# A change to a kernel

A Trainium2 kernel in Tile. Each change is traced through the code before it is run; then its result is given, and at the end why.

## The inputs

From the reference program:

~~~python
kernel_name = 'mk_xattn_seq_d4_seqx_r4_7b808c'
~~~

The reference program's inputs, by name, type and shape:

~~~text
x: float32 [8, 256, 512]
ctx_2048: float32 [8, 256, 512]
mask_1x1xSxS2_fc1: float32 [1, 1, 256, 256]
mask_Bx1xSxS2_ff1: float32 [8, 1, 256, 256]
L0_xattn_Wqkv0: float32 [3072, 256]
L0_xattn_Wqkv1: float32 [3072, 256]
L0_xattn_Winj0: float32 [3072, 256]
L0_xattn_Winj1: float32 [3072, 256]
L0_xattn_Wo: float32 [256, 1024]
L0_xattn_bo: float32 [256]
L0_xattn_r_w_bias: float32 [16, 64]
L1_xattn_ln1_w: float32 [512]
L1_xattn_ln1_b: float32 [512]
L1_xattn_ln2_w: float32 [512]
L1_xattn_ln2_b: float32 [512]
L1_xattn_maa_x: float32 [512]
L1_xattn_maa_w: float32 [512]
L1_xattn_maa_k: float32 [512]
L1_xattn_maa_v: float32 [512]
L1_xattn_maa_r: float32 [512]
L1_xattn_maa_g: float32 [512]
L1_xattn_maa_w1: float32 [512, 160]
L1_xattn_maa_w2: float32 [5, 32, 512]
L1_xattn_time_decay: float32 [512]
L1_xattn_decay_w1: float32 [512, 64]
L1_xattn_decay_w2: float32 [64, 512]
L1_xattn_faaaa: float32 [32, 16, 1]
L1_xattn_Wr: float32 [512, 512]
L1_xattn_Wk: float32 [512, 512]
L1_xattn_Wv: float32 [512, 512]
L1_xattn_Wg: float32 [512, 512]
L1_xattn_Wo: float32 [512, 512]
L1_xattn_gn_w: float32 [512]
L1_xattn_gn_b: float32 [512]
L1_xattn_fmaa_k: float32 [512]
L1_xattn_fmaa_r: float32 [512]
L1_xattn_fWk: float32 [512, 512]
L1_xattn_fWr: float32 [512, 512]
L1_xattn_fWv: float32 [512, 512]
L2_xattn_ln1_s: float32 [512]
L2_xattn_ln1_b: float32 [512]
L2_xattn_w_qkv: float32 [512, 1536]
L2_xattn_b_qkv: float32 [1536]
L2_xattn_w_ao: float32 [512, 512]
L2_xattn_b_ao: float32 [512]
L2_xattn_ln2_s: float32 [512]
L2_xattn_ln2_b: float32 [512]
L2_xattn_w_q: float32 [512, 512]
L2_xattn_b_q: float32 [512]
L2_xattn_w_kv: float32 [512, 1024]
L2_xattn_b_kv: float32 [1024]
L2_xattn_w_co: float32 [512, 512]
L2_xattn_b_co: float32 [512]
L2_xattn_ln3_s: float32 [512]
L2_xattn_ln3_b: float32 [512]
L2_xattn_w1: float32 [512, 2048]
L2_xattn_b1: float32 [2048]
L2_xattn_w2: float32 [2048, 512]
L2_xattn_b2: float32 [512]
L3_xattn_theta_w: float32 [128, 256]
L3_xattn_theta_b: float32 [128]
L3_xattn_phi_w: float32 [128, 256]
L3_xattn_phi_b: float32 [128]
L3_xattn_g_w: float32 [128, 256]
L3_xattn_g_b: float32 [128]
L3_xattn_w_w: float32 [256, 128]
L3_xattn_w_b: float32 [256]
L3_xattn_bn_gamma: float32 [256]
L3_xattn_bn_beta: float32 [256]
L3_xattn_bn_mean: float32 [256]
L3_xattn_bn_var: float32 [256]
~~~

## The kernel

This version passes the check below. Parts that the changes do not touch are left out, as marked.

~~~python
from contextlib import ExitStack
import numpy as np
import concourse.bass as bass
import concourse.tile as tile
from concourse import mybir
from concourse._compat import with_exitstack
from concourse.masks import make_identity
F32 = mybir.dt.float32
AF = mybir.ActivationFunctionType
ALU = mybir.AluOpType
AX = mybir.AxisListType
PSUM = bass.MemoryType.PSUM
# ... lines 13 to 76 left out
class Filler:
    def __init__(self):
        self.at = {}
    def put(self, slot, fn):
        self.at.setdefault(slot, []).append(fn)
# ... lines 82 to 85 left out
        for at in sorted(k for k in self.at if k <= slot):
            self.run(at)
def stage_l0(g, pools):
    nc, tc, I = g.nc, g.tc, g.I
    X = {}
    DH, NP, L = 64, 8, D
# ... lines 92 to 118 left out
    def qk_first(b, pr, t):
        zb, u = X[b], us[b]
        pp = ps.tile([P, L], F32, tag="mm", name="qkp", bufs=4)
        for ch in range(2):
            c = slice(ch * 256, ch * 256 + 256)
            for i, src in enumerate((zb, u)):
# ... lines 125 to 135 left out
    def act_sums(b):
# ... lines 137 to 153 left out
        acts[b] = dict(enumerate(
# ... lines 155 to 182 left out
    def load_sums(kind, b, i, n):
        t = sums_tile(kind, b, i, n)
        tc.keep_in_program_order(nc.sync.dma_start(out=t, in_=sd[kind, i][:, n]))
        if n:
            (a11, a12, _, a22), view, of = parts(kind, b, i)
            (s1, s2), (s3, s4) = map(view, combos[kind, b, i])
            combos[kind, b, i] = dict(enumerate(map(of, (a11, a12, s4, a22, s1, s2, s3)), 1))
# ... lines 190 to 197 left out
    def weight_sums2(kind, b, i):
# ... lines 199 to 203 left out
        combos[kind, b, i] = dict(enumerate(map(of, (a11, a12, s4, a22, s1, s2, s3)), 1))
# ... lines 205 to 259 left out
    def scores(b, un, it):
        ic = slice(it * 64, (it + 1) * 64)
        sp = ps.tile([P, 2, L], F32, tag="s", name="sp", bufs=2)
        for h in range(2):
            r = slice(h * DH, (h + 1) * DH)
            for a in range(2):
                nc.tensor.matmul(
                    sp[a * 64 : (a + 1) * 64, h, :], lhsT=qs[b, 2 * un + a][r, ic],
                    rhs=ks[b, 2 * un + a][r, :], start=True, stop=True,
# ... lines 269 to 271 left out
        maxs.append((sp, nmax, (b, un, it)))
# ... lines 273 to 294 left out
    def turn():
        pe, (b, un, it) = probs.pop(0)
        if it == 0:
            pts[b, un] = wk.tile([P, 8, 2, L], F32, tag="pt", name="pt", bufs=1)
        nc.vector.transpose(pts[b, un][:, it], pe)
# ... lines 300 to 309 left out
    def load_v(b, un):
        vr = vrs[b, un] = wk.tile([P, 16, P], F32, tag="vr", name="vr", bufs=1)
        for r in range(4):
            tc.keep_in_program_order(nc.sync.dma_start(
                out=vr[32 * r : 32 * r + 32],
                in_=vd[b, un // 2][un % 2 * 2 + r // 2].rearrange("(k n) c -> k n c", n=16),
            ))
    def values(b, un):
        pt, vr = pts.pop((b, un)), vrs.pop((b, un))
# ... lines 319 to 323 left out
                    nc.tensor.matmul(
                        av[r][h * DH : (h + 1) * DH], lhsT=vr[rows_, kb, h * DH : (h + 1) * DH],
                        rhs=pt[rows_, :, h, 32 * kb : 32 * kb + 32], start=(kb == 0), stop=(kb == 15),
                    )
        for a in range(2):
            avs[b, 2 * un + a] = wk.tile([P, L], F32, tag="av_sb", name="av_sb", bufs=6)
        for r in range(4):
            nc.scalar.copy(avs[b, 2 * un + r // 2].rearrange("p (i r q) -> p r i q", i=8, r=2)[:, r % 2], av[r])
    def load_wo(part):
        w = g.wpool.tile([P, 4, S], F32, tag="w", name="wo")
        wo.append(w)
        tc.keep_in_program_order(nc.sync.dma_start(
            out=w, in_=I["WoT"].rearrange("(n k p) o -> n p k o", n=2, p=P)[part]
        ))
    wo = []
    def out_proj(b, n):
        part, mt, c, zb = n // 4, n % 4 // 2, slice(256 * (n % 2), 256 * (n % 2) + 256), X[b]
        op = ps.tile([P, 256], F32, tag="mm", name="op", bufs=4)
        for p in range(4 * part, 4 * part + 4):
            nc.tensor.matmul(
                op, lhsT=wo[0][:, p % 4, mt * P : (mt + 1) * P], rhs=avs[b, p][:, c],
                start=p % 4 == 0, stop=p % 4 == 3,
            )
        if n % 4 == 3:
            wo.pop()
        if part:
            nc.vector.tensor_tensor(zb[:, mt, c], op, zb[:, mt, c], ALU.add)
        else:
            nc.vector.scalar_tensor_tensor(
                zb[:, mt, c], op, g.pv("bo", mt), zb[:, mt, c], ALU.add, ALU.add
            )
    rows = {}
    def norm_sum(b):
        zb = X[b]
        rows[b] = wk.tile([P, L], F32, tag="rs", name="zs", bufs=2)
        nc.gpsimd.tensor_tensor(rows[b], zb[:, 0, :], zb[:, 1, :], ALU.add)
    def norm_mean(b):
        zb = X[b]
        mp = ps.tile([P, L], F32, tag="mm", name="mp", bufs=4)
        nc.tensor.matmul(mp, lhsT=ones, rhs=rows.pop(b), start=True, stop=True)
        sq = [wk.tile([P, L], F32, tag="rs", name="sq", bufs=2) for _ in range(ST)]
        for k in range(ST):
            nc.vector.tensor_tensor(zb[:, k, :], zb[:, k, :], mp, ALU.subtract)
            nc.gpsimd.tensor_tensor(sq[k], zb[:, k, :], zb[:, k, :], ALU.mult)
        nc.gpsimd.tensor_tensor(sq[0], sq[0], sq[1], ALU.add)
        rows[b] = sq[0]
    def norm_var(b):
        zb = X[b]
        vp = ps.tile([P, L], F32, tag="mm", name="vp", bufs=4)
        nc.tensor.matmul(vp, lhsT=ones, rhs=rows.pop(b), start=True, stop=True)
        rs = wk.tile([P, L], F32, tag="rs", name="rs", bufs=2)
        nc.scalar.activation(rs, vp, AF.Ln, bias=g.eps)
        nc.scalar.activation(rs, rs, AF.Exp, scale=-0.5)
        rows[b] = rs
    def norm_scale(b, k):
        nc.gpsimd.tensor_tensor(X[b][:, k, :], X[b][:, k, :], rows[b], ALU.mult)
    def store(b):
        g.x1[b] = g.dram([P, ST, D], f"x1_{b}")
        nc.sync.dma_start(out=g.x1[b], in_=X.pop(b))
    fill = Filler()
    LEAD = 5.2
    def put_group(at, *of):
        if first_use(*of):
            if of not in raw:
                fill.put(at - LEAD, lambda: load_w(*of))
            fill.put(at - 2 + 0.45, lambda: weight_sums(*of))
            fill.put(at - 1 + 0.45, lambda: weight_sums2(*of))
            fill.put(at - 0.55, store_sums)
            fill.put(at + 0.45, store_sums)
        else:
            for n in range(2):
                fill.put(at + n - LEAD, lambda n=n: load_w(*of, (n,)))
                fill.put(at + n - LEAD, lambda n=n: load_sums(*of, n))
        fill.put(at + 0.3, lambda: group(*of))
        fill.put(at + 1.3, lambda: group2(*of))
    for b in range(B):
        s = 3 * NP * b
        if b:
            fill.put(s - 16.8, lambda b=b: load_u(b))
            steps = act_sums(b)
# ... lines 404 to 415 stand in the diff
            fill.put(s + at, lambda part=part: load_wo(part))
        e = s + 3 * NP
        fill.put(e + 0.45, lambda b=b: norm_sum(b))
        fill.put(e + 1.6, lambda b=b: norm_mean(b))
        fill.put(e + 3.45, lambda b=b: norm_var(b))
        for k in range(ST):
            fill.put(e + (4.48, 6.48)[k], lambda b=b, k=k: norm_scale(b, k))
        fill.put(e + 6.9, lambda b=b: store(b))
    for n in range(12):
        fill.put(13.4 + 1.5 * n, g.middle.load_const)
    fill.put(36.4, g.middle.scale_consts)
    fill.put(48.4, lambda: g.middle.early(sm, ps))
    for n, at in enumerate((114, 116, 117, 119, 119, 121, 123, 124, 125, 126, 127)):
        fill.put(1.5 * at + 0.9, lambda n=n: g.middle.fill.until(n - 30))
    every = [(b, un) for b in range(B) for un in range(NP // 2)]
    qk_first(0, 0, 0)
    qk_first(0, 0, 1)
    raw.pop(("qk", 0, 0))
    list(act_sums(0))
    for n in range(-1, len(every)):
        nxt, t = every[n + 1] if n + 1 < len(every) else None, 6 * n
        if n >= 0:
            exp()
            norm()
            norm2()
            turn()
        fill.until(t + 1.5)
        if nxt:
            for it in range(2):
                scores(*nxt, it)
                exp()
            norm()
        if n >= 0:
            values(*every[n])
        if nxt:
            norm2()
            norm()
            norm2()
            scores(*nxt, 2)
            exp()
            turn()
            turn()
        fill.until(t + 2.2)
        for step, its in ((2, (3,)), (3, (4, 5)), (4, (6,)), (5, (7,))):
            if nxt:
                norm()
            fill.until(t + step + 0.5)
            for it in its if nxt else ():
                norm2()
                scores(*nxt, it)
                turn()
                if it == 4:
                    exp()
                    norm()
            fill.until(t + step + 0.95)
            if nxt and its != (7,):
                exp()
    fill.put(193, lambda: g.middle.fill.until(-10))
    fill.until(999)
MCONST = {
    "maa_w1": (CT, 160), "maa_w2p": (D,), "maa_w2g": (D,), "decay_w1": (CT, 64), "decay_w2": (D,),
    "s0": (B, CT, 2, 8),
    "bones": (P,), "bmean": (P,), "cmean": (P,),
    "esel": (4, P), "gsel": (4, 32),
    "bfa": (CT, P),
}
NMB, NMC = (
    sum(int(np.prod(s)) for n, s in MCONST.items() if (list(MCONST).index(n) < 5) == first)
    for first in (True, False)
)
class Middle:
    def __init__(self, tc, g, cp, wpool):
        self.tc, self.g, self.cp, self.wpool = tc, g, cp, wpool
        self.consts = self.load_consts()
    def load_const(self):
        next(self.consts, None)
    def load_consts(self):
        tc, g, cp = self.tc, self.g, self.cp
        nc, I = g.nc, g.I
        self.c, at = {}, 0
# ... lines 496 to 530 left out
    def plan(self):
# ... lines 532 to 576 left out
        def lora(b):
            xf = t_.pop(("xxx", b))
            tp = mm("tp")
            for j, (lo, m) in enumerate(((0, P), (P, 32))):
# ... lines 581 to 962 left out
        after = [
            (19.5, out_proj, 0), (19.8, out_proj, 1),
            (21, cm_norm), (21.6, cm_normed), (21.9, cm_norm_T), (22, cm_mix),
            ((23.4, 25.4, 24.4), cm_k, 0), ((24.3, 25.6, 24.6), cm_k, 1),
            ((23.7, 28.4, 26.4), cm_r, 0), ((26.2, 28.6, 26.6), cm_r, 1),
            ((27.2, 30.4, 28.4), cm_v, 0), ((28.5, 30.6, 28.6), cm_v, 1), ((29.6, 31.6, 29.6), store),
# ... lines 969 to 974 left out
        fill = self.fill = Filler()
        for b in range(B):
            for at, fn, *args in steps + after:
                fill.put(when(b, at), lambda b=b, fn=fn, args=args: fn(b, *args))
        A0 = 8 * B
        for i in range(len(runs)):
# ... lines 981 to 984 left out
            ):
                fill.put(A0 + CT * i + at, lambda i=i, fn=fn, args=args: fn(i, *args))
        runs.append(("m_", 0))
        for at, fn in ((-6.1, at_fetch), (-5.6, at_norm), (-4.9, at_normed), (-4.3, at_norm_T)):
            fill.put(A0 + CT * (2 * B) + at, lambda fn=fn: fn(2 * B))
        fill.put(58, at_consts)
        fill.put(70, at_consts2)
# ... lines 992 to 1009 left out
        for lo, hi, fn in spans:
# ... lines 1011 to 1013 left out
            fill.put(at + 0.01, fn)
            free.append(hi)
        def loop(psums):
# ... lines 1017 to 1020 left out
            for n, at in enumerate(every):
# ... lines 1022 to 1037 left out
            for n, at in enumerate(every):
# ... lines 1039 to 1054 left out
def stage_mlp(g, wk, sm, ps, ln0, l3):
# ... lines 1056 to 1071 left out
    def right_sums(t, b11, b12, b21, b22):
# ... lines 1073 to 1077 left out
        return dict(enumerate((b11, b21, b22, t4, t1, t2, t3), 1))
    def left_sums(t, a11, a12, a21, a22):
# ... lines 1080 to 1084 left out
        return dict(enumerate((a11, a12, s4, a22, s1, s2, s3), 1))
# ... lines 1086 to 1103 left out
    def first(b, q, *ns):
        bank, w, a = mm("proj"), w1s[b, q], acts[b]
        for i, n in enumerate(ns):
# ... lines 1107 to 1140 left out
    def first_plain(b, q):
        c = q % 2 * S
        banks = [mm("proj") for _ in range(2)]
        for half, bank in enumerate(banks):
# ... lines 1145 to 1149 left out
    def inner(b, q, x_lo, x_hi, lo, hi):
        for half, (x, t) in enumerate(((x_lo, lo), (x_hi, hi))):
# ... lines 1152 to 1182 left out
    for n, (b, q) in enumerate(every):
# ... lines 1184 to 1288 left out
def fused_layers(ctx: ExitStack, tc: tile.TileContext, I, out):
# ... lines 1290 to 1335 left out
    for n, (w, b) in enumerate(((1, 0), (1, 2), (2, 0), (2, 2), (1, 1), (1, 3), (2, 1), (2, 3))):
# ... lines 1337 to 1428 left out
~~~

## The check

Each version is built for the chip and then run in the instruction-level simulator with its race detector on. The run must end, and the outputs must be finite and agree with the reference within bounds. A version can fail by a data race, a semaphore race, a deadlock, NaN or inf, wrong values, a read of memory that it has not written, or a refusal by the build. The simulator fills memory that was never written with NaN and refuses most reads of bytes that still belong to an earlier tile. Tile gives a tile its slot at its first write; tiles of one tag take their slots in the order in which the code first writes them, while other ready work may be reordered; a deadlock over slots is found when the kernel is built.

## Change 1, to the kernel above

~~~diff
--- before.py
+++ after.py
@@ -404,12 +404,12 @@
             for at in (-14.5, -14.5, -13.5, -13.5, -13.4, -13.4, -12.8, -12.8, -12.8):
                 fill.put(s + at, lambda steps=steps: next(steps))
             put_group(s - 12, "qk", b, 0)
-        for i, at in enumerate((-8, -6, 0, 6)):
+        for i, at in enumerate((-8, -4, 0, 6)):
             put_group(s + at, "v", b, i)
-        for i, at in enumerate((-10, -4, -2, 2, 4, 8, 10), 1):
+        for i, at in enumerate((-10, -6, -2, 2, 4, 8, 10), 1):
             put_group(s + at, "qk", b, i)
         for un in range(NP // 2):
-            fill.put(s + 6 * un - (3.4 if b or un else 2.4), lambda b=b, un=un: load_v(b, un))
+            fill.put(s + 6 * un - (3.4 if un else 2.4), lambda b=b, un=un: load_v(b, un))
         for n, at in enumerate((12.1, 13.1, 14.1, 15.1, 20.6, 21.6, 22.6, 23.6)):
             fill.put(s + at, lambda b=b, n=n: out_proj(b, n))
         for part, at in enumerate((6.9, 15.4)):
~~~

### Trace

1. The diff by hunks.
   - `v` group 1 of each batch moves from slot `s-6` to `s-4`. It touches the `w` loads, PSUM `mm`, `combos["v", b, 1]` and DRAM `vd`.
   - `qk` group 2 moves from `s-4` to `s-6`. It touches the same kinds of buffers, plus `qs`/`ks` pair 2.
   - `load_v(b, 0)` for b>0 moves from `s-3.4` to `s-2.4`. It touches `vr` (bufs=1) and reads `vd[b, 0]`. Batch 0 already used -2.4, and un>0 keeps 3.4.

2. Group slots. The old order is qk1 -10, v0 -8, v1 -6, qk2 -4, qk3 -2, v2 0, qk4 2, qk5 4, v3 6, qk6 8, qk7 10. The new order is qk1 -10, v0 -8, qk2 -6, v1 -4, qk3 -2, and the rest as before. The set of slots is the same, with none doubled and none empty. Every helper is placed relative to `at`, so two neighbours trade places whole. Within one group the loads at `at - LEAD`, sums at `at - 1.55` and `at - 0.55`, `group` at `at+0.3` and `group2` at `at+1.3` keep their order. Because `first_use(*of)` is called over all v groups and then all qk groups as before, the call order does not change.

3. Is `vd[b, 0]` complete before the load reads it? `load_v` reads `vd[b, un // 2][un % 2 * 2 + r // 2]`, so un 0 and 1 read half 0, and un 2 and 3 read half 1. Half 1 is first read at `s+12-3.4 = s+8.6`, after v3's `group2` at s+7.3. That fits v0 and v1 making half 0, though the body that writes `vd` is left out. With v1 at -4, `group` is at s-3.7 and `group2` at s-2.7. Left at -3.4, the load would have been traced before `group2`. The new `s-2.4` comes after it by 0.3 of a slot, with s=24: 21.3, then 21.6. For b=0 it is -2.7, then -2.4. `sorted(k for k in self.at if k <= slot)` runs them in that order even inside one `until`. Tracing order is enough for Tile to see the read after the write and put a semaphore on it.

4. Does `vr` arrive before its use? For n=4b, t=s, `values(b, 0)` comes after `fill.until(s + 1.5)`, and -2.4 is well below that. For b=0, `until(-6+2.5)` = -3.5, then `until(-3.05)`, then `until(-2.5)`, `until(-2.05)` traces the load. The `values` call comes at n=0, so `vrs.pop((0, 0))` finds its key.

5. Can the single `vr` slot stall? Its previous tile (b-1, 3) is read by `values` at n=4b-1, after `until(s-4.5)`. The new load is traced at s-2.4, later than that read, and the next load of `vr` is at s+2.6, after `values(b, 0)` at s+1.5. The load sits on sync with `keep_in_program_order`. It waits for v1's result, whose weights load at s-9.2, earlier in that order. The later loads, such as s-1.2, are not needed for v1, so no cycle closes.

6. Are `qs`/`ks` written before `scores`, and do the slots hold? Scores (b,1) run at n=4b, from s+1.5, and need pairs 2 and 3. Pair 2 now ends at s-4.7 and pair 3 at s-0.7. Scores (b,0) need pairs 0 and 1, done by s-8.7, and run from s-4.5.
   The early pair 2 could need one more slot, and the tags' bufs are left out. The last scores of (b-1, 3), n=4b-2, t=s-12, come between `until(s-6.5)` and `until(s-6.05)`, so pairs 6 and 7 are finished when qk2 starts at s-5.7. Live then are 0, 1 and 2. The passing schedule already holds four: at s-9.7 pairs 6 and 7 are still read while 0 is held and 1 is being made. Three fits the capacity that demand shows.

7. Weight tiles. Could a separate tag for qk or v weights run short? New qk spacing is -10, -6, -2 against the old -10, -4, -2, and v spacing is -8, -4, 0 against -8, -6, 0. The qk2 load at s-11.2 comes while qk1 is held until s-8.7, the 2-slot overlap of a load lead of 5.2. The closest old spacing, 2, was tighter than 4. In a shared tag the allocation slots are the same for b>0, and only two adjacent users swap. First-use batch 0 also loads qk2 at -11.2, before its sums at -7.55. The allocating helpers are left out.

8. Inputs of the groups. `load_u` at s-16.8 and the `act_sums` steps up to s-12.8 precede both moved groups. Any release after the last use sits with qk7 or v3, which do not move. The fills between -6.7 and -2.7 keep their own slots, and `out_proj` (b-1, 4..7) at s-3.4 to s-0.4 touches `mm`, whose tiles are each consumed in the same call.

9. Weighing. The riskiest new access is the read of `vd[b, 0]` at s-2.4, only 0.3 after v1's `group2`. It is closed by `fill.put(at + 1.3, lambda: group2(*of))`, giving s-2.7, together with the sorted run. The remaining doubt is in left-out tag counts and in where `vd` is stored. No printed line leads to a fault, so the forecast is a pass.

Verdict before the run: it passes the check (chance of passing: 86 in 100).

### Result

The version passed the check. It also gave the right result on a Trainium2 chip.

## Why change 1 passed

A near version produced NaN or inf:

~~~text
NonfiniteError: v1_0_1889 has 32768 nan elements, 50%
~~~

From that version to this one:

~~~diff
--- before.py
+++ after.py
@@ -410,5 +410,5 @@
             put_group(s + at, "qk", b, i)
         for un in range(NP // 2):
-            fill.put(s + 6 * un - (3.4 if b or un else 2.4), lambda b=b, un=un: load_v(b, un))
+            fill.put(s + 6 * un - (3.4 if un else 2.4), lambda b=b, un=un: load_v(b, un))
         for n, at in enumerate((12.1, 13.1, 14.1, 15.1, 20.6, 21.6, 22.6, 23.6)):
             fill.put(s + at, lambda b=b, n=n: out_proj(b, n))
~~~

The easiest place to break was the order in which `load_v(b, 0)` and v group 1's `group2` are traced. `put_group(s + at, "v", b, i)` with `at` = -4 puts `group2` at s-2.7, through `fill.put(at + 1.3, lambda: group2(*of))`. The load reads `vd[b, un // 2]`. `- (3.4 if un else 2.4)` places it at s-2.4. `sorted(k for k in self.at if k <= slot)` runs s-2.7 first, so the write is in the program before the read and Tile can order the pair.

The near version kept `3.4 if b or un`. For b=1 the load stood at 20.6 and `group2` at 21.3, so the read came first in program order and no dependency could hold it back. Its message reports `v1_0_1889` as 50% NaN. That is likely `vd[1, 0]` with v1's half unwritten, since never-written memory is NaN in the simulator. The allocation of `vd` is left out, so the name match is likely, not shown. Batch 0 already used 2.4.

In the passing kernel v1 at -6 gave `group2` at s-4.7, before s-3.4. The rule comes from the code's slot order and the check's NaN fill.

The trace in hindsight. The forecast was right. Step 3 decided it: `group2` at 21.3, load at 21.6, and the old 3.4 would have come first. Step 7's "the 2-slot overlap of a load lead of 5.2" is false: 11.2 - 8.7 = 2.5. Step 2's "over all v groups and then all qk groups" is false for b>0, where `put_group(s - 12, "qk", b, 0)` comes first; that call is unchanged. Step 5's "whose weights load at s-9.2" covers only n=0; the `load_sums` arm also loads at s-8.2, still before s-2.4. Steps 6 and 7 rested on left-out tag counts, step 8 on unseen releases, and step 3 on the unseen writer of `vd`. The pass settles those doubts for this version.

To carry over. When a producer group is moved in a slot-numbered schedule, recompute the slot of its last write and compare it with every DRAM load of that result, for each batch separately, because a load traced before the write gets no dependency on it.
